# A change to a kernel

A Trainium2 kernel in raw Bass for eight cores. Each change is traced through the code before it is run; then its result is given, and at the end why.

## The inputs

From the reference program:

~~~python
kernel_name = 'mk_decoder_preln_d2_seqx_r4_1bd807'
~~~

The reference program's inputs, by name, type and shape, before any split over the cores:

~~~text
x: float32 [8, 256, 256]
ctx_1024: float32 [8, 77, 256]
mask_1x1xSxS2_fk1: float32 [1, 1, 256, 77]
L0_attn_w_qkv: float32 [768, 256]
L0_attn_b_qkv: float32 [768]
L0_attn_qn_w: float32 [16]
L0_attn_kn_w: float32 [16]
L0_attn_w_proj: float32 [256, 256]
L0_attn_b_proj: float32 [256]
L0_xattn_Wq: float32 [256, 256]
L0_xattn_Wk: float32 [256, 256]
L0_xattn_Wv: float32 [256, 256]
L0_xattn_gq: float32 [16]
L0_xattn_bq: float32 [16]
L0_xattn_gk: float32 [16]
L0_xattn_bk: float32 [16]
L0_xattn_Wo: float32 [256, 256]
L0_xattn_bo: float32 [256]
L0_ffn_centroids: float32 [16, 256]
L0_ffn_expert_biases: float32 [16]
L0_ffn_Wr: float32 [16, 256, 256]
L0_ffn_br: float32 [16, 256]
L0_ffn_Ws: float32 [2, 256, 256]
L0_ffn_bs: float32 [2, 256]
L1_attn_Wq: float32 [256, 256]
L1_attn_bq: float32 [256]
L1_attn_Wk: float32 [256, 256]
L1_attn_bk: float32 [256]
L1_attn_Wv: float32 [256, 256]
L1_attn_bv: float32 [256]
L1_attn_Wo: float32 [256, 256]
L1_attn_bo: float32 [256]
L1_attn_head_mask: float32 [16]
L1_xattn_wq_w: float32 [256, 256]
L1_xattn_wq_b: float32 [256]
L1_xattn_wk_w: float32 [256, 256]
L1_xattn_wk_b: float32 [256]
L1_xattn_wv_w: float32 [256, 256]
L1_xattn_wv_b: float32 [256]
L1_xattn_dense_w: float32 [256, 256]
L1_xattn_dense_b: float32 [256]
L1_ffn_sim_matrix: float32 [256, 8]
L1_ffn_gates: float32 [8]
L1_ffn_q_proj: float32 [8, 256, 128]
L1_ffn_k_proj: float32 [8, 256, 128]
L1_ffn_v_proj: float32 [8, 256, 128]
L1_ffn_o_proj: float32 [8, 128, 256]
~~~

## The kernel

This version passes the check below. Parts that the changes do not touch are left out, as marked.

~~~python
import numpy as np
from contextlib import ExitStack
import concourse.bass as bass
from concourse import mybir
fp32 = mybir.dt.float32
fp32r = mybir.dt.float32r
bf16 = mybir.dt.bfloat16
ALU = mybir.AluOpType
ACT = mybir.ActivationFunctionType
AX = mybir.AxisListType
CORES = 8
S, C = 256, 256
SK = 77
H, DH = 16, 16
P = 128
T = S // P
CT = C // P
HG = 4
G = H // HG
# ... lines 20 to 22 left out
N_ROUTED, N_ATTN = 16, 8
TILES_OF = (slice(0, 1), slice(1, 3))
NORM_EPS = 1e-12
ROW = 4 * C
# ... lines 27 to 32 left out
def wait_apart(engine):
    engine.nop(nofuse=True)
class Layer:
    def __init__(self, sync, gpsimd, tensor, scalar, vector):
        self.sync, self.gpsimd, self.tensor, self.scalar, self.vector = sync, gpsimd, tensor, scalar, vector
def tile(t):
    return slice(t * P, (t + 1) * P)
def heads(g):
    return slice(g * HG, (g + 1) * HG)
class Norm:
    def __init__(self, nc, shared, layer, scaled=False):
        self.nc, self.shared, self.scaled = nc, shared, scaled
        self.tiles = T * layer
        self.xc, self.xc_t, self.rstd = shared.xc, shared.xc_t, shared.rstd
    def moments(self, dve, t):
        nc, shared, n = self.nc, self.shared, self.tiles + t + 1
# ... lines 49 to 54 left out
        nc, shared = self.nc, self.shared
# ... lines 56 to 61 left out
    def scale(self, pool):
        nc, shared = self.nc, self.shared
        for t in range(T):
            n = self.tiles + t + 1
            pool.wait_ge(shared.moments_done, n)
            nc.gpsimd.tensor_scalar(shared.var_eps[:, t:t + 1], shared.mean_var[:, t, 1:2], LN_EPS, None, ALU.add).then_inc(shared.var_eps_done, 1)
            pool.wait_ge(shared.var_eps_done, n)
            nc.gpsimd.tensor_tensor(shared.rstd[:, t:t + 1], shared.var_eps[:, t:t + 1], shared.neg_half[:, 0:1], ALU.pow).then_inc(shared.rstd_done, 1)
            pool.wait_ge(shared.rstd_done, n)
    def scale_quickly(self, act, t):
        nc, shared, n = self.nc, self.shared, self.tiles + t + 1
# ... lines 73 to 84 left out
    def wait_transposed(self, engine, t):
        engine.wait_ge(self.shared.xc_t_done, self.tiles + t + 1)
    def wait_scaled(self, engine, t):
        engine.wait_ge(self.shared.rstd_done, self.tiles + t + 1)
# ... lines 89 to 98 left out
BEFORE_IN_PLACE = {6: 2, 7: 3, 10: 4, 11: 6, 8: 7, 9: 10, 14: 11, 15: 8, 12: 9, 13: 14}
PLACE_OF_SCORES = tuple(f"s{n % 3}" for n in range(12)) + ("s0", "m0", "m1", "m2")
# ... lines 101 to 107 stand in the diff
        def sb(n, shape, dt=fp32):
            return ctx.enter_context(nc.sbuf_tensor(f"{name}_{n}", shape, dt))
        def ps(n, shape, dt=fp32):
            return ctx.enter_context(nc.psum_tensor(f"{name}_{n}", shape, dt))
        def signal(n):
            shared.signals.append(nc.alloc_semaphore(f"{name}_{n}"))
            return shared.signals[-1]
        xn_t, rstd = norm.xc_t, norm.rstd
# ... lines 116 to 145 left out
        attn_bank = [weighed_bank[:, 0, :], weighed_bank[:, 0, :], weighed_bank[:, 0, :], place["s1"][:, 0, :]]
# ... lines 147 to 174 left out
        if normed:
            sq_done = signal("sq_done")
# ... lines 177 to 186 left out
        def gpsimd(pool):
# ... lines 188 to 196 left out
            if normed:
                wait_late(pool)
                nc.gpsimd.tensor_tensor(key_gain[:, :], gains[:, 0:2], gains[:, 2:3].broadcast_to([P, 2]), ALU.mult).then_inc(key_gain_done, 1)
# ... lines 200 to 202 left out
            if not normed:
                wait_values(pool)
                pool.wait_ge(v_copied, 1)
# ... lines 206 to 211 stand in the diff
                for c in range(CT):
                    last = nc.tensor.matmul(qk_bank[t][:, :, :].rearrange("p a s -> p (a s)"), xn_t[:, c, tile(t)],
                                            wqkv[:, c, 0:2 * C], start=(c == 0), stop=(c == CT - 1))
                last.then_inc(qk_in_psum, 1)
            def transpose_qk(t):
                pe.wait_ge(qk_scaled, t + 1)
                for m in range(CT):
                    for which, bank, in_psum in ((1, k_t_bank[m], k_t_in_psum), (0, q_t_bank[m], q_t_in_psum)):
                        nc.tensor.transpose(bank[:, tile(t)], qk[:, t, which, tile(m)], shared.ident[:, :]).then_inc(in_psum, 1)
            def project_features(m, which):
                bank, in_psum = ((q_t_bank[m], q_t_in_psum), (k_t_bank[m], k_t_in_psum))[which]
# ... lines 223 to 385 left out
        def scalar(act):
            def square(t):
                act.wait_ge(qk_done, t + 1)
                nc.scalar.activation(qk_sq[:, t, :], qk[:, t].rearrange("p a c -> p (a c)"), ACT.Square).then_inc(sq_done, 1)
# ... lines 390 to 467 left out
            reciprocal(2)
# ... lines 469 to 474 stand in the diff
                norm.wait_scaled(dve, t)
                nc.vector.scalar_tensor_tensor(qk[:, t], qk_bank[t][:, :, :], rstd[:, t:t + 1], biases[:, 0:2 * C].rearrange("p (a c) -> p a c", a=2),
                                               ALU.mult, ALU.add).then_inc(qk_done, 1)
            def mean_squares(t):
                dve.wait_ge(sq_done, t + 1)
# ... lines 480 to 503 left out
            def max_parts(g):
# ... lines 505 to 507 left out
                high, low = (max_columns[:, g, :, :, n] for n in range(2))
# ... lines 509 to 547 left out
            maximum(15)
            denominator(0)
# ... lines 550 to 558 stand in the diff
            divide(3)
            finish_layer(nc, dve, x, out_bank, out_in_psum, x_done, following)
        return Layer(sync, gpsimd, tensor, scalar, vector)
def finish_layer(nc, dve, x, out_bank, out_in_psum, x_done, following):
    for t in range(T):
        dve.wait_ge(out_in_psum, t + 1)
        nc.vector.tensor_tensor(x[:, t, :], out_bank[t], x[:, t, :], ALU.add).then_inc(x_done, 1)
# ... lines 566 to 572 left out
class NormedContextKeys:
    def __init__(self, nc, shared, name, wkv, wq, wait, wait_wq, gain, offset):
        self.wait, self.wait_wq = wait, wait_wq
        self.nc, self.shared, self.wkv, self.wq, self.gain, self.offset = nc, shared, wkv, wq, gain, offset
        self.k_t, self.v = shared.ctx_k_t, shared.ctx_v
        self.in_psum, self.copied, self.worked, self.normed, self.k_t_in_psum, self.k_t_done = (
            nc.alloc_semaphore(f"{name}_{n}") for n in
            ("kv_in_psum", "kv_copied", "kv_worked", "k_normed", "k_t_in_psum", "ctx_k_t_done"))
# ... lines 581 to 589 left out
        ops, shared = self.nc.gpsimd, self.shared
# ... lines 591 to 624 left out
        wq = self.wq[:, :, :].rearrange("p c (h d) -> p (c h) d", d=DH)
# ... lines 626 to 643 left out
class ContextKeys:
    def __init__(self, nc, shared, name, wkv, wait, columns, values_bias):
        self.nc, self.shared, self.wkv, self.wait, self.columns, self.values_bias = nc, shared, wkv, wait, columns, values_bias
        self.k_t, self.v = shared.next_ctx_k_t, shared.next_ctx_v
        self.ones_done, self.in_psum, self.copied = (nc.alloc_semaphore(f"{name}_{n}") for n in ("ctx_ones_done", "kv_in_psum", "kv_copied"))
# ... lines 649 to 651 left out
    def project(self, pe, bank):
# ... lines 653 to 659 left out
        self.nc.tensor.matmul(bank[0:SK, C:2 * C], self.shared.ones[0:1, 0:SK], self.values_bias, start=False, stop=True).then_inc(self.in_psum, 1)
    def copy(self, dve, bank):
        dve.wait_ge(self.in_psum, 1)
        for m in range(CT):
            for e in range(2):
                self.nc.vector.tensor_scalar(self.k_t[:, e, m, :], bank[:, m * SK:(m + 1) * SK], self.shared.parity[:, e:e + 1],
                                             self.columns[:, m, 1 + e:2 + e], ALU.mult, ALU.add).then_inc(self.copied, 1)
        dve.wait_ge(self.ones_done, 1)
# ... lines 668 to 674 stand in the diff
    k_t, v = keys.k_t, keys.v
    with ExitStack() as ctx:
        def sb(n, shape, dt=fp32):
            return ctx.enter_context(nc.sbuf_tensor(f"{name}_{n}", shape, dt))
        def ps(n, shape, dt=fp32):
            return ctx.enter_context(nc.psum_tensor(f"{name}_{n}", shape, dt))
        def signal(n):
            shared.signals.append(nc.alloc_semaphore(f"{name}_{n}"))
            return shared.signals[-1]
        xn_t, rstd = norm.xc_t, norm.rstd
# ... lines 685 to 711 left out
        attn_bank = [pair_bank[0][:, 0, 0:S], pair_bank[0][:, 1, 0:S], tile_bank[0][:, 0:S], tile_bank[1][:, 0:S]] if masked else [b[:, 0:S] for b in 2 * q_bank]
# ... lines 713 to 731 left out
        else:
            sq_done = signal("sq_done")
# ... lines 734 to 738 left out
        def shift(engine, g):
            flat = "p t h s -> p (t h) s"
            return engine.tensor_tensor(shifted[:, g].rearrange(flat), masked_scores[:, g].rearrange(flat),
                                        neg_max[:, g].rearrange("p t h -> p (t h)").unsqueeze(2).broadcast_to([P, T * HG, SK]), ALU.add)
        def sync(sp):
# ... lines 744 to 749 stand in the diff
                pool.wait_ge(shifted_done, G - 1)
                router.unit_columns(pool)
# ... lines 752 to 883 left out
        def scalar(act):
            def square(t):
                act.wait_ge(q_in_psum, t + 1)
                norm.wait_scaled(act, t)
                nc.scalar.activation(q_sq[:, t, :], q_bank[t][:, 0:C], ACT.Square, scale=rstd[:, t:t + 1]).then_inc(sq_done, 1)
# ... lines 889 to 902 left out
            def reciprocals(n, first, last):
# ... lines 904 to 906 left out
                nc.scalar.activation(den[:, first:last], log_den[:, first:last], ACT.Exp, scale=-1.0).then_inc(recip_done, 1)
            if masked:
                router.square(act)
                for t in range(T):
                    norm.scale_quickly(act, t)
# ... lines 912 to 917 stand in the diff
                exponentials(2)
                exponentials(3)
                reciprocals(2, 1, 3)
                reciprocals(3, 3, 4)
            else:
                w_split.wait(act)
# ... lines 924 to 999 left out
BANKS = 4
EARLY_PAIRS = 2
ADDED_AT = 10
class ExpertWeights:
    def __init__(self, nc, weights, high, low, wait):
        self.nc, self.weights, self.high, self.low, self.wait = nc, weights, high, low, wait
        self.high_done = nc.alloc_semaphore("f0_w_high_done")
        self.low_done = nc.alloc_semaphore("f0_w_low_done")
    def round_high(self, act, pair):
        self.nc.scalar.activation(self.high[pair], self.weights[pair], ACT.Copy).then_inc(self.high_done, 1)
    def take_low(self, pool, pair):
        pool.wait_ge(self.high_done, pair + 1)
        self.nc.gpsimd.tensor_tensor(self.low[pair], self.weights[pair], self.high[pair].bitcast(fp32), ALU.subtract).then_inc(self.low_done, 1)
        pool.wait_ge(self.low_done, pair + 1)
def shared_and_routed_experts(nc, shared, name, norm, following, wait_weights, wait_shared, w_split, centroids, bias, ws, wb, at_end):
# ... lines 1015 to 1017 left out
    with ExitStack() as ctx:
        def sb(n, shape, dt=fp32):
            return ctx.enter_context(nc.sbuf_tensor(f"{name}_{n}", shape, dt))
        def ps(n, shape, dt=fp32):
            return ctx.enter_context(nc.psum_tensor(f"{name}_{n}", shape, dt))
        def signal(n):
            shared.signals.append(nc.alloc_semaphore(f"{name}_{n}"))
            return shared.signals[-1]
        xc, u_t, rstd = norm.xc, norm.xc_t, norm.rstd
        u_high = sb("u_high", [P, CT, S], fp32r)
        u_low = sb("u_low", [P, CT, S], fp32r)
        w_high, w_low = w_split.high, w_split.low
        for pair in range(EARLY_PAIRS, PAIRS):
            w_high.append(sb(f"w_high{pair}", [P, CT, 2 * C], fp32r)[:, :, :])
            w_low.append(sb(f"w_low{pair}", [P, CT, 2 * C], fp32r)[:, :, :])
        logits = sb("logits", [P, T, N_ROUTED])
# ... lines 1034 to 1038 left out
        top = sb("top", [P, T, 8])
        best_two = sb("best_two", [P, T, 8])
        others = sb("others", [P, T, N_ROUTED + 6])
# ... lines 1042 to 1046 left out
        u_t_bank = [expert_bank[BANKS - T + t][:, 0:C].rearrange("p (c s) -> p c s", c=CT) for t in range(T)]
# ... lines 1048 to 1052 left out
        u_high_done = signal("u_high_done")
        u_low_done = signal("u_low_done")
# ... lines 1055 to 1061 left out
        best_two_done = signal("best_two_done")
        others_done = signal("others_done")
# ... lines 1064 to 1162 left out
        def vector(dve):
            def take_u_low(t):
                dve.wait_ge(u_high_done, t + 1)
                nc.vector.tensor_tensor(u_low[:, :, tile(t)], u_t_bank[t], u_high[:, :, tile(t)].bitcast(fp32), ALU.subtract)\
                    .then_inc(u_low_done, 1)
# ... lines 1168 to 1231 left out
            for n in range(USES):
# ... lines 1233 to 1238 left out
                if n >= USES - T:
                    dve.wait_ge(pair_added, n + 1)
                    following.moments(dve, n - USES + T)
            for t in range(T):
# ... lines 1243 to 1248 stand in the diff
        self.sq_done, self.in_psum, self.floor_done, self.norm_done, self.sim_done, self.gate_done = (
            nc.alloc_semaphore(f"router_{n}") for n in ("sq_done", "in_psum", "floor_done", "norm_done", "sim_done", "gate_done"))
    def square(self, act):
        self.wait(act)
        self.nc.scalar.activation(self.shared.sim_sq[:, :, :], self.sim[:, :, :], ACT.Square).then_inc(self.sq_done, 1)
        self.nc.scalar.activation(self.gate[:, :], self.gate[:, :], ACT.Exp, scale=-1.0).then_inc(self.gate_done, 1)
    def norms(self, pe):
# ... lines 1256 to 1268 left out
    def unit_columns(self, pool):
        pool.wait_ge(self.floor_done, 1)
        self.nc.gpsimd.tensor_tensor(self.shared.sim_norm[:, :], self.shared.sim_norm[:, :], self.shared.neg_half[:, 0:N_ATTN], ALU.pow)\
            .then_inc(self.norm_done, 1)
        pool.wait_ge(self.norm_done, 1)
# ... lines 1274 to 1280 stand in the diff
        def sb(n, shape, dt=fp32):
            return ctx.enter_context(nc.sbuf_tensor(f"{name}_{n}", shape, dt))
        def ps(n, shape, dt=fp32):
            return ctx.enter_context(nc.psum_tensor(f"{name}_{n}", shape, dt))
        def signal(n):
# ... lines 1286 to 1305 stand in the diff
        gated_used = sb("gated_used", [P, T, N_ATTN])
        masked_logits = sb("masked_logits", [P, T, N_ATTN])
# ... lines 1308 to 1311 left out
        weights = sb("weights", [P, T, N_ATTN])
# ... lines 1313 to 1321 left out
        attn_t = sb("attn_t", [P, S])
        acc = sb("acc", [P, T, C])
        ring = [ps(f"ring{n}", [P, 4 * P]) for n in range(RING)]
        qk_t_bank = ps("qk_t_bank", [P, 2, S])
        route_bank = ps("route_bank", [P, 4, P])
# ... lines 1327 to 1345 stand in the diff
        fallback_done = signal("fallback_done")
        experts_done = signal("experts_done")
# ... lines 1348 to 1356 left out
        ring_used = signal("ring_used")
# ... lines 1358 to 1372 left out
        def sync(sp):
            for t in range(T):
                sp.wait_ge(ring_used, PROJECTED + PAIRS * (t + 1))
# ... lines 1376 to 1393 stand in the diff
                pe.wait_ge(router.sim_done, 1)
                for t in range(T):
                    for c in range(CT):
                        last = nc.tensor.matmul(logits_bank[:, t, :], u_t[:, c, tile(t)], sim[:, c, :], start=(c == 0), stop=(c == CT - 1))
# ... lines 1398 to 1409 stand in the diff
                if t == 1:
                    pe.wait_ge(qk_t_done, 1)
# ... lines 1412 to 1430 left out
            def weigh(t):
# ... lines 1432 to 1434 left out
                for k in range(t + 1):
                    last = nc.tensor.matmul(attn_bank[:, 0, tile(t)], qkv[:, k, 2, :], exps_t[:, TILES_OF[t].start + k, :],
                                            start=(k == 0), stop=(k == t))
                last.then_inc(attn_in_psum, 1)
# ... lines 1439 to 1446 stand in the diff
                norm.transpose(pe, u_t_bank[t], t)
# ... lines 1448 to 1454 stand in the diff
            project(1, 1)
            attend(0)
# ... lines 1457 to 1470 left out
            transpose_exps(1)
            weigh(1)
# ... lines 1473 to 1481 stand in the diff
                    nc.scalar.activation(route_exps[:, t, :], masked_logits[:, t, :], ACT.Exp, bias=neg_top[:, t:t + 1],
                                         accum_out=route_total[:, t:t + 1]).then_inc(route_exps_done, 1)
            def copy_qk_t(t):
                act.wait_ge(qk_t_in_psum, t + 1)
                nc.scalar.activation(qk_t[:, :, tile(t)], qk_t_bank[:, :, tile(t)], ACT.Copy).then_inc(qk_t_done, 1)
            def exponentials(t):
                act.wait_ge(max_done, t + 1)
                nc.scalar.activation(exps[:, TILES_OF[t], :], scores[:, TILES_OF[t], :], ACT.Exp, bias=neg_max[:, t:t + 1],
                                     accum_out=total[:, t:t + 1]).then_inc(exps_done, 1)
            def copy_exps_t(t):
                act.wait_ge(exps_t_in_psum, t + 1)
                nc.scalar.activation(exps_t[:, TILES_OF[t], :], exps_t_bank[:, TILES_OF[t], :], ACT.Copy).then_inc(exps_t_done, 1)
            def copy_attn(t):
# ... lines 1495 to 1503 stand in the diff
                exponentials(t)
# ... lines 1505 to 1510 stand in the diff
                dve.wait_ge(logit_scale_done, 1)
                for t in range(T):
                    nc.vector.scalar_tensor_tensor(logits[:, t, 0:N_ATTN], logits_bank[:, t, :], logit_scale[:, t:t + 1],
# ... lines 1514 to 1546 stand in the diff
                dve.wait_ge(absent_done, 1)
                dve.wait_ge(gated_used_done, 1)
                nc.vector.tensor_tensor(masked_logits[:, :, :], absent[:, :, :], gated_used[:, :, :], ALU.add).then_inc(masked_logits_done, 1)
                dve.wait_ge(masked_logits_done, 1)
                nc.vector.tensor_reduce(neg_top[:, :], masked_logits[:, :, :], AX.X, ALU.max, negate=True).then_inc(neg_top_done, 1)
            def route_weights():
# ... lines 1553 to 1555 left out
                for t in range(T):
                    nc.vector.scalar_tensor_tensor(weights[:, t, :], route_exps[:, t, :], route_recip[:, t:t + 1], experts[:, t, :],
                                                   ALU.mult, ALU.mult).then_inc(weights_done, 1)
            def add_projected(t, i):
                use = t * N_ATTN + i
                dve.wait_ge(ring_filled, use + 1)
# ... lines 1562 to 1571 stand in the diff
                dve.wait_ge(scores_in_psum, t + 1)
                wait_constants(dve)
# ... lines 1574 to 1576 left out
                nc.vector.tensor_reduce(neg_max[:, t:t + 1], scores[:, tiles, :], AX.XY, ALU.max, negate=True).then_inc(max_done, 1)
            def weights_of_outputs(t):
# ... lines 1579 to 1581 left out
                dve.wait_ge(weights_done, T)
                nc.vector.tensor_scalar(out_weights[:, t, :], weights[:, t, :], recip[:, t:t + 1], None, ALU.mult).then_inc(out_weights_done, 1)
# ... lines 1584 to 1590 stand in the diff
                        dve.wait_ge(first_added, t * PAIRS + pair + 1)
                    elif pair >= 1:
                        dve.wait_ge(ring_used, use)
                    src = x[:, t, :] if pair == 0 and k == 0 else acc[:, t, :]
# ... lines 1595 to 1600 stand in the diff
            route_logits()
            add_projected(1, 0)
# ... lines 1603 to 1617 left out
def decoder(nc, w, out):
    with ExitStack() as ctx:
        def sb(n, shape, dt=fp32):
            return ctx.enter_context(nc.sbuf_tensor(n, shape, dt))
        class Shared:
            pass
        shared = Shared()
        shared.signals = []
        shared.x = sb("x_res", [P, T, C])
        shared.sim_sq = sb("sim_sq", [P, CT, N_ATTN])
        shared.sim_norm = sb("sim_norm", [P, N_ATTN])
        shared.stats = sb("stats", [P, T, 6])
        shared.mean_var = sb("mean_var", [P, T, 2])
        shared.var_eps = sb("var_eps", [P, T])
        shared.rstd = sb("rstd", [P, T])
        shared.xc = sb("xc", [P, T, C])
        shared.xc_t = sb("xc_t", [P, CT, S])
        shared.ident = sb("ident", [P, P])
        shared.ident_bf = sb("ident_bf", [P, P], bf16)
        shared.ones = sb("ones", [P, P])
        shared.neg_half = sb("neg_half", [P, T * H])
        shared.rms_eps = sb("rms_eps", [P, 1])
        shared.ln_eps = sb("ln_eps", [P, 1])
        shared.bias_row = shared.ident[:, DH:DH + 1]
        shared.ctx_t = sb("ctx_t", [P, CT, SK])
        shared.ctx_kv = sb("ctx_kv", [P, 2 * C])
        shared.ctx_work = sb("ctx_work", [P, C])
        shared.ctx_halves = sb("ctx_halves", [P, CT * H, DH // 2])
        shared.ctx_sums = sb("ctx_sums", [P, H])
        shared.wq_sums = sb("wq_sums", [P, CT * H])
        shared.ctx_k_t = sb("ctx_k_t", [P, 2, CT, SK])
        shared.ctx_v = sb("ctx_v", [SK, H, 2 * DH])
        shared.next_ctx_k_t = sb("next_ctx_k_t", [P, 2, CT, SK])
# ... lines 1651 to 1668 stand in the diff
                  mask=sb("x1_mask", [P, T, SK]))
        size = 3 * CT * N_ATTN * P
# ... lines 1671 to 1676 stand in the diff
            "row": [(row[0:1, :], w["row"])],
            "columns": [(columns[:, :], w["columns"])],
# ... lines 1679 to 1709 left out
        shared.stats_done = nc.alloc_semaphore("stats_done")
        shared.moments_done = nc.alloc_semaphore("moments_done")
        shared.var_eps_done = nc.alloc_semaphore("var_eps_done")
        shared.rstd_done = nc.alloc_semaphore("rstd_done")
        shared.xc_done = nc.alloc_semaphore("xc_done")
        shared.xc_t_in_psum = nc.alloc_semaphore("xc_t_in_psum")
        shared.xc_t_done = nc.alloc_semaphore("xc_t_done")
# ... lines 1717 to 1724 left out
        causal_done = nc.alloc_semaphore("causal_done")
        masks_done = nc.alloc_semaphore("masks_done")
        stored = nc.alloc_semaphore("stored")
        def start_loads(sp, *layers):
            for layer in layers:
                for dst, src in loads[layer]:
                    sp.dma_start(dst, src).then_inc(loaded[layer], 16)
        def wait_loaded(layer):
            return lambda engine: engine.wait_ge(loaded[layer], 16 * len(loads[layer]))
# ... lines 1734 to 1736 left out
        shared.keep_warm = keep_warm
# ... lines 1738 to 1805 left out
            nc.gpsimd.tensor_tensor(a1["wo"][:, :, :], a1["wo"][:, :, :], head_mask[:, :].unsqueeze(2).broadcast_to([P, G, C]), ALU.mult)\
                .then_inc(masks_done, 1)
            nc.gpsimd.tensor_scalar(x1["mask"][:, :, :], x1["mask"][:, :, :], -1e9, None, ALU.mult).then_inc(masks_done, 1)
# ... lines 1809 to 1818 left out
        keys1 = ContextKeys(nc, shared, "x1", x1["wkv"], wait_next, of_x1, row[0:1, 3 * C:4 * C])
        router = Router(nc, shared, f1["sim"], f1["gate"], wait_loaded("rest"), lambda pe: pe.wait_ge(causal_done, 3))
        def wait_row(engine):
            engine.wait_ge(row_done, 2)
        norms = [Norm(nc, shared, n, scaled=n in (3, 4)) for n in range(6)]
# ... lines 1824 to 1853 left out
        def wait_all(sp):
            sp.wait_ge(stored, 16 * T)
            for layer in loads:
                wait_loaded(layer)(sp)
        def wait_late(engine):
            wait_loaded("a0_late")(engine)
# ... lines 1860 to 1868 stand in the diff
                prepare_shared_weights(pool)
                for pair in range(EARLY_PAIRS):
                    w_split.take_low(pool, pair)
            first = [
                self_attention(nc, shared, "a0", norms[0], norms[1], keys=keys0, opening=Opening, wait_weights=wait_loaded("a0"), wait_late=wait_late,
                               wait_row=wait_row, wait_values=wait_loaded("a0_values"), wait_copied=wait_copied, **a0),
                cross_attention(nc, shared, "x0", norms[1], norms[2], keys0, x0["wq"], x0["wo"], wait_loaded("x0_late"), columns[:, 5:7],
                                at_end=at_end, w_split=w_split, next_keys=keys1, wait_weights=keys0.wait_queries),
                shared_and_routed_experts(nc, shared, "f0", norms[2], norms[3], wait_loaded("f0"), wait_shared_weights, w_split,
                                          f0["centroids"], f0["bias"], f0["ws"], f0["wb"], at_end=prepare_later_layers),
            ]
# ... lines 1880 to 1891 stand in the diff
    f = {k: np.asarray(v) for k, v in inputs.items()}
    def rows(weights):
# ... lines 1894 to 1918 left out
    columns = np.concatenate([
# ... lines 1920 to 1965 left out
~~~

## The check

Each version is built for the chip and then run in the instruction-level simulator with its race detector on. The run must end, and the outputs must be finite and agree with the reference within bounds. A version can fail by a data race, a semaphore race, a deadlock, NaN or inf, wrong values, a read of memory that it has not written, or a refusal by the build. The simulator fills memory that was never written with NaN and refuses most reads of bytes that still belong to an earlier tile.

## Change 1, to the kernel above

~~~diff
--- before.py
+++ after.py
@@ -101,7 +101,7 @@
 def maxima_until(n):
     return MAXIMA_ORDER.index(n) + 1
 def self_attention(nc, shared, name, norm, following, wqkv, wo, wait_weights, wait_late, wait_values, columns=None, values_bias=None, biases=None,
-                   gains=None, wait_row=None, keys=None, opening=None, start_others=None, wait_copied=None):
+                   gains=None, wait_row=None, keys=None, opening=None, start_others=None, wait_copied=None, w_split=None):
     x = shared.x
     normed = gains is not None
     with ExitStack() as ctx:
@@ -206,6 +206,8 @@
                 nc.gpsimd.tensor_tensor(v[:, :, :, 0:DH], v[:, :, :, 0:DH],
                                         values_bias.rearrange("p (h d) -> p h d", d=DH).unsqueeze(1).broadcast_to([P, T, H, DH]), ALU.add).then_inc(v_done, 1)
                 pool.wait_ge(v_done, 1)
+                for i in range(BY_VECTOR + BY_SCALAR):
+                    w_split.take_low(pool, i)
         def tensor(pe):
             def project_tokens(t):
                 norm.wait_transposed(pe, t)
@@ -469,6 +471,9 @@
             reciprocal(3)
             if keys:
                 keys.copy_keys(act, keys_bank)
+            if not normed:
+                for i in range(BY_VECTOR, BY_VECTOR + BY_SCALAR):
+                    w_split.round_by_scalar(act, i)
         def vector(dve):
             def projected(t):
                 dve.wait_ge(qk_in_psum, t + 1)
@@ -550,9 +555,16 @@
             maximum(12)
             maximum(13)
             max_parts(3)
+            if not normed:
+                w_split.round_by_vector(dve, 0)
             divide(0)
             denominator(1)
+            if not normed:
+                w_split.round_by_vector(dve, 1)
             divide(1)
+            if not normed:
+                for i in range(2, BY_VECTOR):
+                    w_split.round_by_vector(dve, i)
             denominator(2)
             divide(2)
             denominator(3)
@@ -668,7 +680,7 @@
         self.nc.vector.tensor_copy(self.v[:, :, 0:DH], bank[0:SK, C:2 * C].rearrange("p (h d) -> p h d", d=DH)).then_inc(self.copied, 1)
     def wait_keys(self, pe):
         pe.wait_ge(self.copied, 2 * CT + 1)
-def cross_attention(nc, shared, name, norm, following, keys, wq, wo, wait_late, columns, mask=None, at_start=None, at_end=None, w_split=None, router=None,
+def cross_attention(nc, shared, name, norm, following, keys, wq, wo, wait_late, columns, mask=None, at_start=None, at_end=None, w_split=None, router=None, attention_weights=None,
                     next_keys=None, wait_weights=None):
     x = shared.x
     masked = mask is not None
@@ -744,6 +756,8 @@
             pass
         def gpsimd(pool):
             if masked:
+                for i in range(BY_VECTOR + BY_SCALAR, N_ATTN):
+                    attention_weights.take_low(pool, i)
                 for g in range(G - 1):
                     pool.wait_ge(max_done, g + 1)
                     shift(nc.gpsimd, g).then_inc(shifted_done, 1)
@@ -912,6 +926,8 @@
                 for t in range(T):
                     norm.transposed(act, xn_bank[t], t)
                 copy_q(0)
+                for i in range(BY_VECTOR + BY_SCALAR, N_ATTN):
+                    attention_weights.round_by_scalar(act, i)
                 exponentials(0)
                 exponentials(1)
                 reciprocals(1, 0, 1)
@@ -1243,6 +1259,36 @@
                 following.centre(dve, t)
         return Layer(sync, gpsimd, tensor, scalar, vector)
 RING = 4
+IN_FRONT = 7
+BY_VECTOR = 5
+BY_SCALAR = 2
+class AttentionWeights:
+    def __init__(self, nc, weights, high, low, wait):
+        self.nc, self.weights, self.high, self.low, self.wait = nc, weights, high, low, wait
+        self.high_by_vector = nc.alloc_semaphore("f1_w_high_by_vector")
+        self.high_by_scalar = nc.alloc_semaphore("f1_w_high_by_scalar")
+        self.low_done = nc.alloc_semaphore("f1_w_low_done")
+    def round_by_vector(self, dve, i):
+        if i == 0:
+            self.wait(dve)
+        self.nc.vector.tensor_copy(self.high[:, :, i], self.weights[:, :, i]).then_inc(self.high_by_vector, 1)
+    def round_by_scalar(self, act, i):
+        if i == BY_VECTOR:
+            self.wait(act)
+        self.nc.scalar.activation(self.high[:, :, i], self.weights[:, :, i], ACT.Copy).then_inc(self.high_by_scalar, 1)
+    def take_low(self, pool, i):
+        if i < BY_VECTOR:
+            pool.wait_ge(self.high_by_vector, i + 1)
+        else:
+            pool.wait_ge(self.high_by_scalar, i - BY_VECTOR + 1)
+        self.nc.gpsimd.tensor_tensor(self.low[:, :, i], self.weights[:, :, i], self.high[:, :, i].bitcast(fp32), ALU.subtract).then_inc(self.low_done, 1)
+        pool.wait_ge(self.low_done, i + 1)
+    def wait_parts(self, pe, i):
+        if i < BY_VECTOR:
+            pe.wait_ge(self.high_by_vector, i + 1)
+        else:
+            pe.wait_ge(self.high_by_scalar, i - BY_VECTOR + 1)
+        pe.wait_ge(self.low_done, i + 1)
 class Router:
     def __init__(self, nc, shared, sim, gate, wait, wait_ones):
         self.nc, self.shared, self.sim, self.gate, self.wait, self.wait_ones = nc, shared, sim, gate, wait, wait_ones
@@ -1274,7 +1320,7 @@
         self.nc.gpsimd.tensor_tensor(self.sim[:, :, :], self.sim[:, :, :], self.shared.sim_norm[:, :].unsqueeze(1).broadcast_to([P, CT, N_ATTN]),
                                      ALU.mult).then_inc(self.sim_done, 1)
         pool.wait_ge(self.sim_done, 1)
-def attention_of_experts(nc, shared, name, norm, router, wqkv, wo, causal, store, wait_weights, wait_constants):
+def attention_of_experts(nc, shared, name, norm, router, w_split, wo, causal, store, wait_weights, wait_constants):
     x = shared.x
     sim, gate = router.sim, router.gate
     with ExitStack() as ctx:
@@ -1286,20 +1332,19 @@
             shared.signals.append(nc.alloc_semaphore(f"{name}_{n}"))
             return shared.signals[-1]
         xc, u_t, rstd = norm.xc, norm.xc_t, norm.rstd
-        un_sq = sb("un_sq", [P, T, C])
+        u_high = sb("u_high", [P, CT, S], fp32r)
+        u_low = sb("u_low", [P, CT, S], fp32r)
+        var_rstd = sb("var_rstd", [P, T])
         norm_sq = sb("norm_sq", [P, T])
         norm_sq_eps = sb("norm_sq_eps", [P, T])
         norm_recip = sb("norm_recip", [P, T])
         logit_scale = sb("logit_scale", [P, T])
         scaled_experts = sb("scaled_experts", [P, T, N_ATTN])
-        logits = sb("logits", [P, T, N_ATTN + 6])
-        active = sb("active", [P, T, N_ATTN])
-        n_active = sb("n_active", [P, T])
-        inactive = sb("inactive", [P, T])
+        logits = sb("logits", [P, T, N_ATTN + 7])
+        fallback = sb("fallback", [P, T, 1])
         top = sb("top", [P, T, 8])
         best_two = sb("best_two", [P, T, 8])
-        others = sb("others", [P, T, N_ATTN + 6])
-        fallback = sb("fallback", [P, T, N_ATTN])
+        others = sb("others", [P, T, N_ATTN + 7])
         experts = sb("experts", [P, T, N_ATTN])
         gated = sb("gated", [P, T, N_ATTN])
         absent = sb("absent", [P, T, N_ATTN])
@@ -1327,19 +1372,27 @@
         scores_bank = ps("scores_bank", [P, 4, P])
         attn_bank = ps("attn_bank", [P, 2, S])
         logits_bank = route_bank[:, 0, 0:T * N_ATTN].rearrange("p (t e) -> p t e", t=T)
+        in_front = [ring[0][:, :], ring[1][:, :], qk_t_bank[:, :, :].rearrange("p a s -> p (a s)"), scores_bank[:, :, :].rearrange("p a k -> p (a k)"),
+                    attn_bank[:, :, :].rearrange("p a s -> p (a s)"), ring[2][:, :], ring[3][:, :]]
+        used_again = {IN_FRONT: 0, IN_FRONT + 1: 1, IN_FRONT + 2: 5, IN_FRONT + 3: 6}
+        def bank_of(use):
+            return in_front[use] if use < IN_FRONT else ring[(use - IN_FRONT) % RING][:, :]
+        def wait_bank(pe, use):
+            if use >= IN_FRONT:
+                pe.wait_ge(ring_used, used_again.get(use, use - RING) + 1)
         u_t_bank = [ring[RING - T + t][:, 0:C].rearrange("p (c s) -> p c s", c=CT) for t in range(T)]
         exps_t_bank = route_bank[:, 0:3, :]
         constants_done = signal("constants_done")
-        sq_done = signal("sq_done")
+        u_high_done = signal("u_high_done")
+        u_low_done = signal("u_low_done")
+        var_rstd_done = signal("var_rstd_done")
+        norm_sq_done = signal("norm_sq_done")
         norm_eps_done = signal("norm_eps_done")
         norm_done = signal("norm_done")
         logit_scale_done = signal("logit_scale_done")
         scaled_experts_done = signal("scaled_experts_done")
         logits_in_psum = signal("logits_in_psum")
         logits_done = signal("logits_done")
-        active_done = signal("active_done")
-        n_active_done = signal("n_active_done")
-        inactive_done = signal("inactive_done")
         top_done = signal("top_done")
         best_two_done = signal("best_two_done")
         others_done = signal("others_done")
@@ -1376,18 +1429,21 @@
                 store(sp, t)
         def gpsimd(pool):
             def token_norms():
-                pool.wait_ge(sq_done, T)
-                wait_apart(pool)
-                nc.gpsimd.tensor_scalar(norm_sq_eps[:, :], norm_sq[:, :], NORM_EPS ** 2, None, ALU.max).then_inc(norm_eps_done, 1)
+                norm.wait_scaled(pool, T - 1)
+                nc.gpsimd.tensor_tensor(var_rstd[:, :], shared.mean_var[:, :, 1], rstd[:, :], ALU.mult).then_inc(var_rstd_done, 1)
+                pool.wait_ge(var_rstd_done, 1)
+                nc.gpsimd.tensor_tensor(norm_sq[:, :], var_rstd[:, :], rstd[:, :], ALU.mult).then_inc(norm_sq_done, 1)
+                pool.wait_ge(norm_sq_done, 1)
+                nc.gpsimd.tensor_scalar(norm_sq_eps[:, :], norm_sq[:, :], float(C), NORM_EPS ** 2, ALU.mult, ALU.max).then_inc(norm_eps_done, 1)
                 pool.wait_ge(norm_eps_done, 1)
                 nc.gpsimd.tensor_tensor(norm_recip[:, :], norm_sq_eps[:, :], shared.neg_half[:, 0:T], ALU.pow).then_inc(norm_done, 1)
                 pool.wait_ge(norm_done, 1)
                 nc.gpsimd.tensor_tensor(logit_scale[:, :], norm_recip[:, :], rstd[:, :], ALU.mult).then_inc(logit_scale_done, 1)
             norm.scale(pool)
+            token_norms()
             nc.gpsimd.memset(logits[:, :, N_ATTN:], -4.0).then_inc(constants_done, 1)
             pool.wait_ge(constants_done, 1)
             nc.gpsimd.memset(best_two[:, :, 2:8], -4.0).then_inc(constants_done, 1)
-            token_norms()
         def tensor(pe):
             def route():
                 norm.wait_transposed(pe, T - 1)
@@ -1398,12 +1454,19 @@
                 last.then_inc(logits_in_psum, 1)
             def project(t, i):
                 use = t * N_ATTN + i
-                bank = ring[use % RING][:, 0:3 * P]
-                if use >= RING:
-                    pe.wait_ge(ring_used, use - RING + 1)
-                norm.wait_transposed(pe, T - 1 if use >= RING - T else t)
-                for c in range(CT):
-                    last = nc.tensor.matmul(bank, u_t[:, c, tile(t)], wqkv[:, c, i, :, :].rearrange("p n d -> p (n d)"), start=(c == 0), stop=(c == CT - 1))
+                bank = bank_of(use)[:, 0:3 * P]
+                wait_bank(pe, use)
+                if use >= IN_FRONT - T:
+                    norm.wait_transposed(pe, T - 1)
+                    pe.wait_ge(u_low_done, T)
+                pe.wait_ge(u_high_done, t + 1)
+                pe.wait_ge(u_low_done, t + 1)
+                w_split.wait_parts(pe, i)
+                products = ((u_high, w_split.high), (u_low, w_split.high), (u_high, w_split.low))
+                for k, (u_part, w_part) in enumerate(products):
+                    for c in range(CT):
+                        last = nc.tensor.matmul(bank, u_part[:, c, tile(t)], w_part[:, c, i, :, :].rearrange("p n d -> p (n d)"),
+                                                start=(k == 0 and c == 0), stop=(k == len(products) - 1 and c == CT - 1))
                 last.then_inc(ring_filled, 1)
             def transpose_qk(t):
                 pe.wait_ge(ring_used, N_ATTN * (t + 1))
@@ -1439,8 +1502,8 @@
             def output(t, pair):
                 use = PROJECTED + t * PAIRS + pair
                 pe.wait_ge(attn_done, t + 1)
-                pe.wait_ge(ring_used, use - RING + 1)
-                nc.tensor.matmul(ring[use % RING][:, :], attn_t[:, tile(t)], wo[:, 2 * pair:2 * pair + 2, :].rearrange("p a c -> p (a c)"),
+                wait_bank(pe, use)
+                nc.tensor.matmul(bank_of(use), attn_t[:, tile(t)], wo[:, 2 * pair:2 * pair + 2, :].rearrange("p a c -> p (a c)"),
                                  start=True, stop=True).then_inc(ring_filled, 1)
             shared.keep_warm(ring[0][:, 0:S], f"{name}_norm")
             for t in range(T):
@@ -1448,7 +1511,7 @@
             wait_weights(pe)
             for i in range(N_ATTN):
                 project(0, i)
-                if i == RING - T - 1:
+                if i == 0:
                     route()
             project(1, 0)
             transpose_qk(0)
@@ -1473,9 +1536,8 @@
             for pair in range(PAIRS):
                 output(1, pair)
         def scalar(act):
-            def square(t):
-                norm.wait_scaled(act, t)
-                nc.scalar.activation(un_sq[:, t, :], xc[:, t, :], ACT.Square, scale=rstd[:, t:t + 1], accum_out=norm_sq[:, t:t + 1]).then_inc(sq_done, 1)
+            def round_u(t):
+                nc.scalar.activation(u_high[:, :, tile(t)], u_t_bank[t], ACT.Copy).then_inc(u_high_done, 1)
             def exponentials_of_routes():
                 act.wait_ge(neg_top_done, 1)
                 for t in range(T):
@@ -1495,9 +1557,9 @@
                 act.wait_ge(attn_in_psum, t + 1)
                 nc.scalar.activation(attn_t[:, tile(t)], attn_bank[:, 0, tile(t)], ACT.Copy).then_inc(attn_done, 1)
             norm.transposed(act, u_t_bank[0], 0)
+            round_u(0)
             norm.transposed(act, u_t_bank[1], 1)
-            square(0)
-            square(1)
+            round_u(1)
             exponentials_of_routes()
             for t in range(T):
                 copy_qk_t(t)
@@ -1505,6 +1567,9 @@
                 copy_exps_t(t)
                 copy_attn(t)
         def vector(dve):
+            def take_u_low(t):
+                dve.wait_ge(u_high_done, t + 1)
+                nc.vector.tensor_tensor(u_low[:, :, tile(t)], u_t_bank[t], u_high[:, :, tile(t)].bitcast(fp32), ALU.subtract).then_inc(u_low_done, 1)
             def choose():
                 dve.wait_ge(logits_in_psum, 1)
                 dve.wait_ge(router.gate_done, 3)
@@ -1514,33 +1579,26 @@
                                                    gate[:, :], ALU.mult, ALU.subtract).then_inc(logits_done, 1)
                 dve.wait_ge(logits_done, T)
                 dve.wait_ge(constants_done, 2)
-                real = logits[:, :, 0:N_ATTN]
-                nc.vector.tensor_scalar(active[:, :, :], real, 0.0, None, ALU.is_gt).then_inc(active_done, 1)
                 for t in range(T):
                     nc.vector.max(top[:, t, :], logits[:, t, :]).then_inc(top_done, 1)
-                dve.wait_ge(active_done, 1)
-                nc.vector.tensor_reduce(n_active[:, :], active[:, :, :], AX.X, ALU.add).then_inc(n_active_done, 1)
                 dve.wait_ge(top_done, T)
-                nc.vector.tensor_copy(best_two[:, :, 0:2], top[:, :, 0:2]).then_inc(best_two_done, 1)
-                dve.wait_ge(n_active_done, 1)
-                nc.vector.tensor_scalar(inactive[:, :], n_active[:, :], 0.0, None, ALU.is_equal).then_inc(inactive_done, 1)
-                dve.wait_ge(best_two_done, 1)
+                nc.vector.tensor_scalar(fallback[:, :, :], top[:, :, 0:1], 0.0, 8.0, ALU.is_le, ALU.mult).then_inc(fallback_done, 1)
+                nc.vector.tensor_copy(best_two[:, :, 0:1], top[:, :, 0:1]).then_inc(best_two_done, 1)
+                dve.wait_ge(fallback_done, 1)
+                nc.vector.scalar_tensor_tensor(best_two[:, :, 1:2], fallback[:, :, :], -4.0, top[:, :, 1:2], ALU.add, ALU.min).then_inc(best_two_done, 1)
+                dve.wait_ge(best_two_done, 2)
                 wait_apart(dve)
                 for t in range(T):
                     nc.vector.match_replace(others[:, t, :], best_two[:, t, :], logits[:, t, :], 4.0).then_inc(others_done, 1)
-                dve.wait_ge(others_done, T)
-                nc.vector.tensor_tensor(fallback[:, :, :], others[:, :, 0:N_ATTN], real, ALU.not_equal).then_inc(fallback_done, 1)
-                dve.wait_ge(fallback_done, 1)
-                dve.wait_ge(inactive_done, 1)
-                for t in range(T):
-                    nc.vector.scalar_tensor_tensor(experts[:, t, :], fallback[:, t, :], inactive[:, t:t + 1], active[:, t, :],
-                                                   ALU.mult, ALU.add).then_inc(experts_done, 1)
-                for t in range(T):
-                    dve.wait_ge(experts_done, t + 1)
-                    nc.vector.tensor_scalar(scaled_experts[:, t, :], experts[:, t, :], rstd[:, t:t + 1], None, ALU.mult).then_inc(scaled_experts_done, 1)
+                for t in range(T):
+                    dve.wait_ge(others_done, t + 1)
+                    nc.vector.tensor_scalar(scaled_experts[:, t, :], others[:, t, 0:N_ATTN], 0.0, rstd[:, t:t + 1], ALU.is_gt, ALU.mult)\
+                        .then_inc(scaled_experts_done, 1)
                 dve.wait_ge(scaled_experts_done, T)
             def route_logits():
+                nc.vector.tensor_scalar(experts[:, :, :], others[:, :, 0:N_ATTN], 0.0, None, ALU.is_gt).then_inc(experts_done, 1)
                 nc.vector.tensor_scalar(gated[:, :, :], logits[:, :, 0:N_ATTN], 0.0, None, ALU.max).then_inc(gated_done, 1)
+                dve.wait_ge(experts_done, 1)
                 nc.vector.tensor_scalar(absent[:, :, :], experts[:, :, :], 1.0, 1e9, ALU.subtract, ALU.mult).then_inc(absent_done, 1)
                 dve.wait_ge(gated_done, 1)
                 nc.vector.tensor_tensor(gated_used[:, :, :], gated[:, :, :], experts[:, :, :], ALU.mult).then_inc(gated_used_done, 1)
@@ -1562,10 +1620,10 @@
                 expert = scaled_experts[:, t, i:i + 1]
                 total_t = qkv[:, t].rearrange("p a d -> p (a d)")
                 if i == 0:
-                    nc.vector.tensor_scalar(total_t, ring[use % RING][:, 0:3 * P], expert, None, ALU.mult).then_inc(ring_used, 1)
+                    nc.vector.tensor_scalar(total_t, bank_of(use)[:, 0:3 * P], expert, None, ALU.mult).then_inc(ring_used, 1)
                 else:
                     dve.wait_ge(ring_used, use)
-                    nc.vector.scalar_tensor_tensor(total_t, ring[use % RING][:, 0:3 * P], expert, total_t, ALU.mult, ALU.add)\
+                    nc.vector.scalar_tensor_tensor(total_t, bank_of(use)[:, 0:3 * P], expert, total_t, ALU.mult, ALU.add)\
                         .then_inc(ring_used, 1)
             def maximum(t):
                 tiles = TILES_OF[t]
@@ -1584,7 +1642,7 @@
                 dve.wait_ge(out_weights_done, t + 1)
             def add_output(t, pair):
                 use = PROJECTED + t * PAIRS + pair
-                bank = ring[use % RING][:, :].rearrange("p (a c) -> p a c", a=2)
+                bank = bank_of(use).rearrange("p (a c) -> p a c", a=2)
                 dve.wait_ge(ring_filled, use + 1)
                 for k in range(2):
                     if k == 1:
@@ -1595,6 +1653,8 @@
                     dst = x[:, t, :] if pair == PAIRS - 1 and k == 1 else acc[:, t, :]
                     nc.vector.scalar_tensor_tensor(dst, bank[:, k, :], out_weights[:, t, 2 * pair + k:2 * pair + k + 1], src, ALU.mult, ALU.add)\
                         .then_inc((first_added, ring_used)[k], 1)
+            for t in range(T):
+                take_u_low(t)
             choose()
             for i in range(N_ATTN):
                 add_projected(0, i)
@@ -1651,18 +1711,13 @@
         shared.next_ctx_v = sb("next_ctx_v", [SK, H, 2 * DH])
         shared.selector = sb("selector", [P, P], bf16)
         warm = sb("warm", [P, S], bf16)
-        row = sb("row", [P, ROW])
-        biases = sb("biases", [P, 3 * C])
         columns = sb("columns", [P, COLUMNS])
         shared.parity = columns[:, 0:2]
         of_a1, of_x1 = (columns[:, 11 + n * 3 * CT:11 + (n + 1) * 3 * CT].rearrange("p (m n) -> p m n", m=CT) for n in range(2))
-        a0 = dict(wqkv=sb("a0_wqkv", [P, CT, 3 * C]), biases=biases, wo=sb("a0_wo", [P, G, C]), gains=columns[:, 2:5])
-        x0 = dict(wq=sb("x0_wq", [P, CT, C]), wkv=sb("x0_wkv", [P, CT, 2 * C]), wo=sb("x0_wo", [P, G, C]))
         experts = sb("experts", [P, CT * (N_ROUTED + 1) * C])
         f0 = dict(centroids=sb("f0_centroids", [P, CT, N_ROUTED]), bias=sb("f0_bias", [P, N_ROUTED]), wb=sb("f0_wb", [N_ROUTED + 2, C]),
                   wr=experts[:, 0:CT * N_ROUTED * C].rearrange("p (a e c) -> p a e c", a=CT, e=N_ROUTED),
                   ws=experts[:, CT * N_ROUTED * C:].rearrange("p (a c) -> p a c", a=CT))
-        ws_pair = sb("f0_ws_pair", [P, CT, 2, C])
         a1 = dict(wqkv=sb("a1_wqkv", [P, CT, 3 * C]), wo=sb("a1_wo", [P, G, C]), columns=of_a1, values_bias=sb("a1_values_bias", [P, C])[:, :])
         head_mask = sb("a1_head_mask", [P, G])
         x1 = dict(wq=sb("x1_wq", [P, CT, C]), wkv=sb("x1_wkv", [P, CT, 2 * C]), wo=sb("x1_wo", [P, G, C]),
@@ -1671,6 +1726,14 @@
         f1 = dict(sim=sb("f1_sim", [P, CT, N_ATTN]), gate=sb("f1_gate", [P, N_ATTN]), causal=sb("f1_causal", [P, 3, P]),
                   wqkv=experts[:, 0:size].rearrange("p (a e n d) -> p a e n d", a=CT, e=N_ATTN, n=3),
                   wo=experts[:, size:size + N_ATTN * C].rearrange("p (e c) -> p e c", e=N_ATTN))
+        first_half = ExitStack()
+        def of_first_half(n, shape, dt=fp32):
+            return first_half.enter_context(nc.sbuf_tensor(n, shape, dt))
+        row = of_first_half("row", [P, ROW])
+        biases = of_first_half("biases", [P, 3 * C])
+        a0 = dict(wqkv=of_first_half("a0_wqkv", [P, CT, 3 * C]), biases=biases, wo=of_first_half("a0_wo", [P, G, C]), gains=columns[:, 2:5])
+        x0 = dict(wq=of_first_half("x0_wq", [P, CT, C]), wkv=of_first_half("x0_wkv", [P, CT, 2 * C]), wo=of_first_half("x0_wo", [P, G, C]))
+        ws_pair = of_first_half("f0_ws_pair", [P, CT, 2, C])
         by_tile = "b (t p) c -> p (b t) c"
         loads = {
             "first": [(shared.x[:, :, :], w["x"].rearrange(by_tile, p=P))],
@@ -1860,9 +1923,9 @@
             wait_loaded("columns")(engine)
         def wait_copied(engine):
             engine.wait_ge(keys0.copied, 1)
-        with ExitStack() as split:
-            high = [split.enter_context(nc.sbuf_tensor(f"f0_w_high{n}", [P, CT, 2 * C], fp32r))[:, :, :] for n in range(EARLY_PAIRS)]
-            low = [split.enter_context(nc.sbuf_tensor(f"f0_w_low{n}", [P, CT, 2 * C], fp32r))[:, :, :] for n in range(EARLY_PAIRS)]
+        with first_half:
+            high = [of_first_half(f"f0_w_high{n}", [P, CT, 2 * C], fp32r)[:, :, :] for n in range(EARLY_PAIRS)]
+            low = [of_first_half(f"f0_w_low{n}", [P, CT, 2 * C], fp32r)[:, :, :] for n in range(EARLY_PAIRS)]
             pairs = [f0["wr"][:, :, 2 * n:2 * n + 2, :].rearrange("p a e c -> p a (e c)") for n in range(N_ROUTED // 2)]
             w_split = ExpertWeights(nc, pairs, high, low, wait_loaded("f0"))
             def at_end(pool):
@@ -1880,12 +1943,15 @@
         run(first)
         nc.clear_and_free_semaphores(shared.signals)
         nc.all_engine_barrier()
+        f1_w_high = sb("f1_w_high", [P, CT, N_ATTN, 3, P], fp32r)
+        f1_w_low = sb("f1_w_low", [P, CT, N_ATTN, 3, P], fp32r)
+        attention_weights = AttentionWeights(nc, f1["wqkv"], f1_w_high[:, :, :, :, :], f1_w_low[:, :, :, :, :], wait_loaded("f1"))
         run([
-            self_attention(nc, shared, "a1", norms[3], norms[4], start_others=lambda sp: start_loads(sp, "f1"),
+            self_attention(nc, shared, "a1", norms[3], norms[4], start_others=lambda sp: start_loads(sp, "f1"), w_split=attention_weights,
                            wait_weights=wait_loaded("rest"), wait_late=wait_masks, wait_values=wait_loaded("rest"), **a1),
-            cross_attention(nc, shared, "x1", norms[4], norms[5], keys1, x1["wq"], x1["wo"], wait_loaded("rest"), of_x1, mask=x1["mask"], router=router,
+            cross_attention(nc, shared, "x1", norms[4], norms[5], keys1, x1["wq"], x1["wo"], wait_loaded("rest"), of_x1, mask=x1["mask"], router=router, attention_weights=attention_weights,
                             wait_weights=wait_masks),
-            attention_of_experts(nc, shared, "f1", norms[5], router, f1["wqkv"], f1["wo"], f1["causal"], store,
+            attention_of_experts(nc, shared, "f1", norms[5], router, attention_weights, f1["wo"], f1["causal"], store,
                                  wait_loaded("f1"), wait_constants),
         ], wait_all)
 def laid_out(inputs):
~~~

### Trace

**Step 1. Hunks in order.**
- `self_attention` gains `w_split`. For a1 (`not normed`), pool takes lows 0..6 last, scalar rounds 5 and 6 last, and vector rounds 0, 1 and 2..4 around the divides.
- `cross_attention` gains `attention_weights`. In x1, pool takes low 7 first and scalar rounds 7 after `copy_q(0)`.
- A new class `AttentionWeights` has three semaphores.
- f1: `un_sq` goes and `u_high`/`u_low` arrive. Token norms come from variance, expert choice is rewritten, and logits are 15 wide.
- f1 banks: seven `in_front` banks, then a ring of four. Each projection becomes three fp32r products.
- `decoder`: row, biases and the a0, x0 and `ws_pair` weights move to `first_half`, closed before `f1_w_high`/`f1_w_low` are allocated.

**Step 2. The split counters.** Vector increments `high_by_vector` at i = 0..4. Scalar increments `high_by_scalar` at i = 5, 6, 7. Pool takes i = 0..6 in a1 and i = 7 in x1, each followed by `pool.wait_ge(self.low_done, i + 1)`.
- i=0: vector value 1, low 1.
- i=5: `i - BY_VECTOR + 1` = 1, low 6.
- i=7: scalar value 3, low 8.

Each semaphore has one incrementing engine. All eight slices of both buffers are written, and `wait_parts` asks for exactly these numbers. Vector waits for the f1 load at i=0 and scalar at i=5. Pool reads the raw weights only after one of those engines has rounded the slice, so the load is ordered for it too.

**Step 3. Can the pool block someone it waits for?** In a1 the lows stand after `pool.wait_ge(v_done, 1)`, and `def tensor` follows, so no a1 pool work comes after them. They wait for vector and scalar, whose supply of values was already given. In x1, low 7 needs `round_by_scalar(7)`, behind `copy_q(0)` and before `exponentials(0)`. The printed work in front on scalar is `router.square`, `scale_quickly` and `transposed`; these need loads, moments and transposes, not the pool's shifts. The projection feeding `copy_q(0)` is partly left out, but its printed inputs are the normalised tokens and weights. No cycle appears.

**Step 4. The u parts.** Scalar runs `norm.transposed(act, u_t_bank[0], 0)`, then `round_u(0)` on the same bank. Vector's `take_u_low(0)` waits `u_high_done` 1 and reads ring[2], while scalar may be on ring[3]: different banks. For t=1 vector waits for 2. The two readers of a bank are therefore never concurrent. Is ring[2] overwritten too soon? Use 5 is the first to write it, and `use >= IN_FRONT - T` is 5 >= 5, giving `pe.wait_ge(u_low_done, T)`. Use 6 on ring[3] passes the same wait.

**Step 5. Bank reuse by hand.**
- Use 0 is ring[0], with no wait; only PE's own warm-up wrote there.
- Use 7: (7-7)%4 = 0, waits `ring_used` 1, which frees use 0.
- Use 8: ring[1], waits 2.
- Use 9: ring[2], `used_again` 5, waits 6.
- Use 10: ring[3], waits 7.
- Use 11: ring[0], last held use 7, waits 8.
- Use 16 (first output): (16-7)%4 = 1, last held use 12, waits 13.
- The last use, 19: ring[0], last held use 15, waits 16.

Vector chains the increments in order, so each value identifies one use.

Uses 2, 3 and 4 borrow the qk, scores and attention banks. `transpose_qk(0)` waits `N_ATTN * (t + 1)` = 8, so vector has finished all of tile 0 first; scores and attention output depend on that transpose. Bank 4 therefore has no overlapping reader.

**Step 6. Banks that alias x1.** The borrowed banks are now written earlier than before. Could x1's `finish_layer` still be reading? PE first transposes both tiles, which needs the centred tile 1, made after both residual adds. By then x1's output reads are past.

**Step 7. PE against vector.** `project(0, 0)` needs `u_low_done` 1, and vector takes both lows before `choose()`. `route()` follows i=0, so logits arrive before vector's `choose` waits for them. Use 7 needs only use 0 consumed. Progress continues.

**Step 8. Token norms.** The old sum was Σ(xc·rstd)²; the new value is C·var·rstd². With the population variance of centred tokens these agree, and the epsilon remains a max. `norm.scale(pool)` waited `moments_done` for both tiles, covering `mean_var[:, :, 1]`. Each new pool instruction is followed by its semaphore wait before its reader, as the Trainium skill's GPSIMD page demands between Pool instructions through SBUF. The old wait on the scalar accumulators loses its object.

**Step 9. Expert choice.** Active token: top > 0, `fallback` 0, so best_two[1] = min(-4, second) = -4. Match list: top plus seven values of -4, against seven pads (columns 8..14). The top becomes 4, the pads become 4, and real positives stay > 0: the chosen set is the positive set. Inactive token: `fallback` 8, second value min(4, second) = second, six -4 against seven pads; both best become 4, the rest stay <= 0. This matches the old rule, given logits above -4, which the old pads assumed too.

`constants_done` 2 covers pads and best_two[2:8]; `best_two_done` 2 covers columns 0 and 1. `dve.wait_ge(others_done, t + 1)` orders the scaled mask. In `route_logits`, `experts` is written first and `experts_done` 1 is awaited before `absent`. The removed waits on active, n_active and inactive guarded only removed buffers.

**Step 10. Operands.** `tensor_scalar` with an immediate and a `[P, 1]` pointer is an ordinary form. Pool touches only SBUF. Vector's subtraction takes one PSUM input. Each product streams 384 columns, 1536 bytes, inside a 2 KiB bank. Start is only on k=0,c=0 and stop on the last of six, with one group per bank. The dropped low×low term is small next to the products kept.

**Step 11. Space and lifetime.** New f1 buffers: 2 × 24576 = 49152 bytes. Released: 4096+3072+6144+4096+2048+4096+4096+4096 = 31744, plus 16384 for early parts, 48128. So a1 has only 1 KiB more below it than a0 had, and a0 carried the normalisation extras. f0 additionally held about six more weight pairs at 8 KiB each, so the second half is unlikely to peak.

Is a released buffer read later? `row[0:1, 3 * C:4 * C]` belongs to keys1, projected in x0 through `next_keys`; `biases` is a0's; the second half uses `columns`, which stays. `nc.all_engine_barrier()` separates the halves. Allocations in left-out lines cannot be checked against the order of release.

**Step 12. Weighing.** No printed line yields a fault. The riskiest new access is the early projection into borrowed and transposition banks. It is closed by `pe.wait_ge(u_low_done, T)`, by `used_again`, and by the wait for eight uses in `transpose_qk`. Residual risk lies in left-out lines. The forecast is that the version passes.

Verdict before the run: it passes the check (chance of passing: 82 in 100).

### Result

The version passed the check. It also gave the right result on a Trainium2 chip.

## Why change 1 passed

A near version failed with a data race:

~~~text
RaceCondition: Single-core race (core 0)
WRITE(f1_logits) without proper synchronization with prior op READ(x1_probs) which is PE instruction #697, but this WRITE is only synchronized with PE instructions through #661.
Prior Instruction I-1899 :  PE Matmult out=[dt.float32@x1_pair_bank0_set+65536:[[1024, 32], [1, 256]]] in=[dt.float32@x1_probs_set+512:[[4096, 77], [1, 256]], dt.float32@next_ctx_v_set+256:[[512, 77], [1, 32]]] start_tensor_calc=True stop_tensor_calc=True tile_size=(128, 32) tile_position=(0, 64) 
[cut]
~~~

From that version to this one:

~~~diff
--- before.py
+++ after.py
@@ -1440,9 +1440,9 @@
                 pool.wait_ge(norm_done, 1)
                 nc.gpsimd.tensor_tensor(logit_scale[:, :], norm_recip[:, :], rstd[:, :], ALU.mult).then_inc(logit_scale_done, 1)
+            norm.scale(pool)
+            token_norms()
             nc.gpsimd.memset(logits[:, :, N_ATTN:], -4.0).then_inc(constants_done, 1)
             pool.wait_ge(constants_done, 1)
             nc.gpsimd.memset(best_two[:, :, 2:8], -4.0).then_inc(constants_done, 1)
-            norm.scale(pool)
-            token_norms()
         def tensor(pe):
             def route():
~~~

The easiest place to break is the first write into f1's SBUF. f1's buffers can occupy bytes that x1 used, and each engine enters f1 without a barrier of its own: the only printed `nc.all_engine_barrier()` stands before the second `run`. So a Pool memset of `logits` needs its own ordering behind x1's PE reads.

In this version `norm.scale(pool)` comes first. It runs `pool.wait_ge(shared.moments_done, n)`; for `norms[5]`, `self.tiles` is 10, so n is 11 and 12. The moments of the residual stream follow x1's additions, which wait `out_in_psum`, a PE increment after the attention matmuls. The call of `moments` in `finish_layer` and x1's own increments of `out_in_psum` are left out; the pass of this version bears the order out. The Trainium skill's TensorE page states that matmuls complete in program order.

The near version put both memsets before `norm.scale(pool)`. Its message names that pair: WRITE(f1_logits) against READ(x1_probs), PE instruction #697, with the write ordered only through #661. The differing lines only move `norm.scale(pool)` and `token_norms()` ahead of the memsets. In the kernel before the change, `norm.scale(pool)` also stood first and protected the same memset. The rule comes from the code and the message: a reused byte that another engine read may be written only after a wait, direct or through other engines' waits, or a barrier that covers that last reader.

The trace in hindsight. The forecast was right, but the trace did not reach the deciding risk. Step 9 checked `constants_done` towards later readers, and step 8 tied the moments wait to `mean_var` only; neither asked what x1 still read under `logits`. Step 6 asked that question for PSUM alone.

Step 5 is false: "The last use, 19". With T = 2 and four pairs of eight experts, the last use is 16 + 4 + 3 = 23, on ring[0], waiting `ring_used` 20. Step 8's "as the Trainium skill's GPSIMD page demands" is false: that rule concerns partitions another core wrote, and these operands all start at partition 0. Step 7's "so logits arrive before vector's `choose` waits for them" is not ordered by any printed line: `choose` may reach `dve.wait_ge(logits_in_psum, 1)` first and wait there. Progress holds because neither `project(0, 0)` nor `route()` waits for anything that `choose` gives.

Steps 3, 6 and 11 rested partly on left-out lines; the pass settles those doubts for the simulator, and the separate chip run gave right values.

To carry over. When writes are reordered at the start of a layer whose buffers reuse an earlier layer's bytes, check that the engine's first write there still follows a wait or a barrier that covers the earlier layer's last reader, even if that wait was written for another purpose.
